# A change to a kernel

A Trainium2 kernel in raw Bass. Each change is traced through the code before it is run; then its result is given, and at the end why.

## The inputs

From the reference program:

~~~python
kernel_name = 'mk_sandwich_d1_jaxref_r8_4c7486'
_drawn_inputs = setup_inputs
def setup_inputs(seed: int=0):
    np.random.seed(seed)
    _w = jnp.asarray
    def _L0_attn_setup():
        import jax, jax.numpy as jnp
        import numpy as np
        Bsz, L, D, N = (2, 256, 128, 16)
        LN_EPS = 1e-05
        key = jax.random.key(seed)
        ks = jax.random.split(key, 5)
        A_log = -jnp.broadcast_to(jnp.log(jnp.arange(1, N + 1, dtype=jnp.float32))[None, :], (D, N))
        return {'x': jax.random.normal(ks[0], (Bsz, L, D), jnp.float32), 'W_dt': jax.random.normal(ks[1], (D, D), jnp.float32) * 0.02, 'b_dt': jnp.zeros((D,), jnp.float32), 'W_B': jax.random.normal(ks[2], (N, D), jnp.float32) * 0.02, 'W_C': jax.random.normal(ks[3], (N, D), jnp.float32) * 0.02, 'D_param': jnp.ones((D,), jnp.float32), 'A_log': A_log, 'gamma': jnp.ones((D,), jnp.float32), 'beta': jnp.zeros((D,), jnp.float32)}
    _L0_attn_in = _L0_attn_setup()
    def _L0_ffn_setup():
        import jax, jax.numpy as jnp
        import numpy as np
        B, S, D, H, E = (2, 256, 128, 512, 8)
        TOP_K = 2
        key = jax.random.key(seed)
        ks = jax.random.split(key, 5)
        scale = 0.02
        return {'x': jax.random.normal(ks[0], (B, S, D), dtype=jnp.float32), 'gate_w': jax.random.normal(ks[1], (D, E), dtype=jnp.float32) * scale, 'gate_b': jnp.zeros((E,), dtype=jnp.float32), 'w1': jax.random.normal(ks[2], (E, D, H), dtype=jnp.float32) * scale, 'b1': jnp.zeros((E, H), dtype=jnp.float32), 'w2': jax.random.normal(ks[3], (E, H, D), dtype=jnp.float32) * scale, 'b2': jnp.zeros((E, D), dtype=jnp.float32)}
    _L0_ffn_in = _L0_ffn_setup()
    _d = {'L0_attn_x': _L0_attn_in['x'], 'L0_attn_W_dt': _L0_attn_in['W_dt'], 'L0_attn_b_dt': _L0_attn_in['b_dt'], 'L0_attn_W_B': _L0_attn_in['W_B'], 'L0_attn_W_C': _L0_attn_in['W_C'], 'L0_attn_D_param': _L0_attn_in['D_param'], 'L0_attn_A_log': _L0_attn_in['A_log'], 'L0_attn_gamma': _L0_attn_in['gamma'], 'L0_attn_beta': _L0_attn_in['beta'], 'L0_ffn_gate_w': _L0_ffn_in['gate_w'], 'L0_ffn_gate_b': _L0_ffn_in['gate_b'], 'L0_ffn_w1': _L0_ffn_in['w1'], 'L0_ffn_b1': _L0_ffn_in['b1'], 'L0_ffn_w2': _L0_ffn_in['w2'], 'L0_ffn_b2': _L0_ffn_in['b2']}
    _x0 = _d['L0_attn_x']
    _d['L0_attn_x'] = jax.random.normal(jax.random.fold_in(jax.random.key(seed), 1), (8, 512, 128), dtype=_x0.dtype)
    del _x0
    return _d
def setup_inputs(seed=0):
    import zlib
    import numpy as np
    out = dict(_drawn_inputs(seed))
    spreads = {'L0_attn_b_dt': (0.0, 0.1),
     'L0_attn_D_param': (1.0, 0.2),
     'L0_attn_gamma': (1.0, 0.2),
     'L0_attn_beta': (0.0, 0.1),
     'L0_ffn_gate_b': (0.0, 0.1),
     'L0_ffn_b1': (0.0, 0.1),
     'L0_ffn_b2': (0.0, 0.1)}
    factors = {}
    for name, (base, spread) in spreads.items():
        noise = np.random.default_rng([zlib.crc32(name.encode()), seed]).standard_normal(out[name].shape)
        drawn = base * np.exp(spread * noise) if base else spread * noise
        out[name] = jnp.asarray(drawn.astype(out[name].dtype))
    for name, factor in factors.items():
        out[name] = (out[name] * factor).astype(out[name].dtype)
    return out
~~~

## The kernel

This version passes the check below. Parts that the changes do not touch are left out, as marked.

~~~python
from contextlib import ExitStack
import concourse.bass as bass
from concourse import mybir
F32 = mybir.dt.float32
F32R = mybir.dt.float32r
BF16 = mybir.dt.bfloat16
I32 = mybir.dt.int32
U32 = mybir.dt.uint32
ALU = mybir.AluOpType
ACT = mybir.ActivationFunctionType
AX = mybir.AxisListType
P = 128
EPS = 1e-5
SEQS, T, D, N = 8, 512, 128, 16
E, HID, TOPK = 8, 512, 2
K = T // P
HC = HID // P
PAIRS = N // 2
# ... lines 19 to 38 left out
NH = 3
NCH = 2
NA = 5
# ... lines 42 to 47 stand in the diff
NO = 3
WCOLS = HID + HC
TOP_LINKS, SECOND_LINKS, START_LINKS, SLOT_LINKS = 8, 6, 9, 4
def cut(size):
    return [(g, TILE0[g] + j, min(size, n - j)) for g, n in enumerate(TILES) for j in range(0, n, size)]
LOADS = cut(BATCH)
STORES = cut(OUTS)
LOAD_OF = {q + j: m for m, (_, q, n) in enumerate(LOADS) for j in range(n)}
FIRST_SENT = min(m for m, (g, _, _) in enumerate(LOADS) if g == SENT)
SENT_STORES = [m for m, (g, _, _) in enumerate(STORES) if g == SENT]
STORE_OF = {q + j: m for m, (_, q, n) in enumerate(STORES) for j in range(n)}
END = SEQS * PAIRS
COST = {
    "stats": 1.3, "shift_all": 0.3, "gx": 1.0, "drive": 0.62, "scan": 1.16, "y_stats": 1.3, "x1": 2.7, "x1_shift": 0.2,
    "gate_bias": 0.25, "gate_max": 0.6, "softmax": 2.3, "second": 2.1, "starts": 2.6, "slots": 1.7, "mix": 3.7,
# ... lines 63 to 69 stand in the diff
    "weights_2": 0.4, "clear": 0.4, "rows_out": 0.4, "b_spread": 0.4, "tile_weights": 0.6, "tile_load": 0.4, "tile_store": 0.4,
    "tile_send": 1.27, "yg_load": 0.8, "tile_ids": 0.2, "id_shift": 0.2,
    "store": 0.4,
}
LANDING = {"weights_2": 15.0, "clear": 16.0, "rows_out": 2.0, "spread": 5.5, "b_spread": 4.0, "tile_weights": 3.5, "tile_load": 2.8,
           "tile_store": 2.8, "store": 2.5, "scatter": 2.4, "gather": 2.4,
           "tile_send": 2.4, "yg_load": 3.0}
HOP = 0.18
WARM, WARM_UP, HEAD_WARM, TURN_WARM = 0.26, 16.0, 14, 2
BUSY_UNTIL = {"DVE": 6.1, "ACT": 6.4, "PE": 7.0, "POOL": 2.7, "SP": 8.5}
# ... lines 80 to 89 stand in the diff
def tasks(alone):
    todo = {}
    def at(urgency, kind, i, part, *after):
        todo[kind, i, part] = (urgency, [a for a in after if a in todo or a[1] >= 0])
    def scan_of(n):
# ... lines 95 to 100 stand in the diff
    for g in range(len(GROUPS)):
        at(2, "clear", g, 0, scan_of(PAIRS * FIRST[g] + 6))
    for b in range(1, SEQS):
        at(2.5, "stats", b, 0)
    at(0, "scales_all", 0, 0, *(("stats", b, 0) for b in range(1, SEQS)))
    at(16, "shift_all", 0, 0, ("scales_all", 0, 0))
    for b in range(SEQS):
        n0 = PAIRS * b
        due = scan_of(n0 - PAIRS)
        if b:
            at(3.5, "norm", b, 0, ("shift_all", 0, 0), due)
# ... lines 112 to 118 stand in the diff
        if b:
            at(0, "delta", b, 0, ("rows", b, 0))
        else:
# ... lines 122 to 139 stand in the diff
        at(7, "y_scale", b, 0, ("y_stats", b, 0))
        at(2, "x1", b, 0, ("y_scale", b, 0))
        at(0.5, "x1_scale", b, 0, ("x1", b, 0))
        at(8, "x1_shift", b, 0, ("x1_scale", b, 0))
        at(0, "x2", b, 0, ("x1_shift", b, 0), *(("scatter", b - NX2, r) for r in range(TOPK * K)))
        at(0, "gate_turn", b, 0, ("x2", b, 0))
        at(3, "gate_copy", b, 0, ("gate_turn", b, 0))
        at(1.5, "gate_logits", b, 0, ("gate_copy", b, 0))
        at(6.5, "gate_bias", b, 0, ("gate_logits", b, 0))
    for g in range(len(GROUPS)):
# ... lines 150 to 162 left out
        for m, (gg, q, n) in enumerate(LOADS):
            if gg == g:
                if g == SENT:
                    at(4.5, "tile_ids", m, 0, ("tile_load", m, 0))
                at(12, "tile_load", m, 0, ("tile_turn", m - NB, 0), *([("tile_ids", m - NB, 0)] if LOADS[m - NB][0] == SENT else []),
                   *(("scatter", b, r) for b in range(FIRST[g], LAST[g] + 1) for r in range(TOPK * K)))
                at(4.5, "tile_turn", m, 0, ("tile_load", m, 0), ("tile_copy", m - 1, 0))
                at(18.5, "tile_copy", m, 0, ("tile_turn", m, 0),
                   *([("tile_up", LOADS[m - NB][1] + LOADS[m - NB][2] - 1, 0)] if m >= NB else []))
# ... lines 172 to 180 stand in the diff
            if q == STORES[m][1] + STORES[m][2] - 1:
                kept = [("tile_send", STORES[m - NO][1] + j, 0) for j in range(STORES[m - NO][2])] if m - NO in SENT_STORES else [
                    ("tile_store", m - NO, 0)]
                at(5, "tile_keep", m, 0, ("tile_down", q, 0), *kept)
                if g == SENT:
                    for j in range(STORES[m][2]):
                        at(3, "tile_send", STORES[m][1] + j, 0, ("tile_keep", m, 0), ("tile_ids", LOAD_OF[STORES[m][1] + j], 0))
                else:
                    at(0.5, "tile_store", m, 0, ("tile_keep", m, 0))
        for b in range(FIRST[g], LAST[g] + 1):
# ... lines 191 to 194 left out
            for r in range(TOPK * K if g != SENT else 0):
                at(7.5, "gather", b, r, *([("weigh", END - 1, 0)] if b >= NYG else []),
                   *(("tile_store", m, 0) for m, (gg, _, _) in enumerate(STORES) if gg == g))
            at(3, "bias_mix", b, 0, ("weigh_copy", b, 0), ("store", b - NMIX, 0), ("slots", len(GROUPS) - 1, 0),
               *([("yg_load", b, 0)] if g == SENT else (("gather", b, r) for r in range(TOPK * K))))
            at(2, "mix", b, 0, ("bias_mix", b, 0), ("slots", len(GROUPS) - 1, 0))
            at(12, "mix_scale", b, 0, ("mix", b, 0))
            at(23, "mix_shift", b, 0, ("mix_scale", b, 0))
            at(7, "result", b, 0, ("mix_shift", b, 0))
# ... lines 204 to 210 stand in the diff
    for _ in range(2):
        steps = planned(alone)
        last = max(time for time, kind, i, _ in steps if kind == "scan") + COST["scan"]
        alone = 1 + max(i for time, kind, i, _ in steps if kind == "tile_up" and time < last)
    return planned(alone), alone
def paced(steps):
    scans = max(time for time, kind, _, _ in steps if kind == "scan")
    outs = sorted(time + COST[kind] for time, kind, _, _ in steps if kind == "tile_down")
    return {(kind, b, r): sum(out < time for out in outs) for time, kind, b, r in steps if kind in ROW_DMA and time > scans}
def planned(alone):
# ... lines 221 to 223 left out
    for key, (_, after) in todo.items():
# ... lines 225 to 230 left out
    misc_free = 0.0
# ... lines 232 to 248 left out
    while any(ready.values()):
# ... lines 250 to 261 left out
        while WARM_UP < free["PE"] < best[0] and scans_left and (y_open or not tiles_begun):
# ... lines 263 to 274 left out
        tiles_left -= key[0] == "tile_down"
        tiles_begun += key[0] == "tile_down"
# ... lines 277 to 283 left out
        if (key[0], key[1]) == misc_user:
            misc_user = None
            misc_free = free[engine] + HOP
# ... lines 287 to 289 left out
def program(nc, x, w_dt_t, w_bc_t, b_dt, d_param, a_log, gamma, beta, gate_w, gate_b, w1_rows, w2, b2, out):
# ... lines 291 to 294 left out
    rows_dram = [nc.dram_tensor(f"rows_dram{i}", [2 * N, T], F32, kind="Internal").ap() for i in range(2)]
    x_in = x.rearrange("b (k p) d -> b p k d", p=P)
    x_out = out.rearrange("b (k p) d -> b p k d", p=P)
    with ExitStack() as ctx:
        def sb(name, shape, dt=F32):
            return ctx.enter_context(nc.sbuf_tensor(name, shape, dt))
        def bank(name, n=1):
            return ctx.enter_context(nc.psum_tensor(name, [P, 512 * n], F32))
        ident = sb("ident", [P, P])
        ones = sb("ones", [P, P])
        before = sb("before", [P, P])
# ... lines 306 to 312 left out
        w_bc = sb("w_bc", [D, 2 * N])
        decay = sb("decay", [P, N])
# ... lines 315 to 332 left out
        u_t = sb("u_t", [D, 2, T])
        xa = sb("xa", [D, 2, T])
        sp_l = sb("sp_l", [D, T])
        sp_r = sb("sp_r", [D, T])
        dt = sb("dt", [D, 2, T])
# ... lines 338 to 343 stand in the diff
        st_y = sb("st_y", [P, K, 6])
        mv_y = sb("mv_y", [P, K, 2])
        lv_y = sb("lv_y", [P, K])
# ... lines 347 to 353 left out
        x2 = sb("x2", [P, NX2, K, D + 1])
# ... lines 355 to 394 left out
        hid_t = sb("hid_t", [P, NHT, HID])
# ... lines 396 to 404 left out
        u_ps = [bank(f"u_ps{i}") for i in range(NU)]
        gx_ps = bank("gx_ps")
        y_ps = bank("y_ps")
        misc = bank("misc")
        out_ps = bank("out_ps")
        hid_ps = [bank(f"hid_ps{i}") for i in range(NHID)]
        names = """pool_set dve_set small small_w small_a w2_in decay_exp decay_set zero_set stats moments logs scales
            x_shift normed normed_u turned_u skip_ready turned xa_ready rows_ps rows_ready z_ps sp_read sp_abs sp_exp sp_log
            dt_ready gx_ready decayed driven scanned weighed reduced y_stats y_mom y_log y_scale
            x1_ready x1_stats x1_mom x1_log x1_scale x1_shift x2_ready x2_turned x2_copied logits_ps logits_ready
# ... lines 415 to 421 stand in the diff
        b_loaded = [ctx.enter_context(nc.semaphore(f"b_loaded{i}")) for i in range(NBR)]
        c_loaded = [ctx.enter_context(nc.semaphore(f"c_loaded{i}")) for i in range(NC)]
        scattered = [ctx.enter_context(nc.semaphore(f"scattered{i}")) for i in range(NX2)]
# ... lines 425 to 433 left out
        def after(eng, sem, n):
            if n > 0:
                eng.wait_ge(sem, n)
# ... lines 437 to 442 left out
            return link
        def hidden(q):
            if q < alone:
# ... lines 446 to 451 stand in the diff
                    parts[kind](i, part)
        def yg(b):
            if b < NYG:
                return yg_first[:, b]
            i = b - NYG
            return c_rep[:].rearrange("p q n t -> p (q n t)")[:, i * TOPK * T:(i + 1) * TOPK * T].rearrange("p (r d) -> p r d", d=D)
# ... lines 458 to 472 left out
        def _(sp):
# ... lines 474 to 476 left out
            def clear(g, _):
                sp.wait_ge(s["zero_set"], 1)
                w = D + (g == SENT)
                sp.dma_start(slots_in[g].rearrange("(j p) d -> p j d", p=P),
                             zeros[:, None, 0:w].to_broadcast([P, TILES[g], w])).then_inc(zeroed[g], 16)
            def rows_out(b, _):
                sp.wait_ge(s["rows_ready"], b + 1)
                if b >= 2:
                    for i in range(NBR):
                        sp.wait_ge(b_loaded[i], 16 * (PAIRS // NBR) * (b - 1))
                    sp.wait_ge(c_loaded[NC - 1], 16 * (b - 1))
                sp.dma_start(rows_dram[b % 2], rows[:, b % 2]).then_inc(rows_stored[b % 2], 16)
            def b_spread(n, _):
# ... lines 490 to 499 stand in the diff
                after(sp, s["weighed"], PAIRS * (b - 1) + 2 * (q + 1))
                sp.dma_start(c_rep[:, q].rearrange("p n t -> p (n t)"),
                                    rows_dram[b % 2][N + CHUNK * q:N + CHUNK * (q + 1), :].rearrange("n t -> (n t)")[None, :]
                                    .to_broadcast([P, CHUNK * T])).then_inc(c_loaded[q], 16)
            def tile_weights(q, _):
                g = max(g for g in range(len(GROUPS)) if TILE0[g] <= q)
                if q == TILE0[g]:
                    sp.wait_ge(s["routed"], g + 1)
                    sp.wait_ge(s["dve_set"], 1)
                e = sp.value_load(expert[0:1, q:q + 1], min_val=0, max_val=E - 1)
                after(sp, s["hid_t_ready"], q - NW + 1)
                sp.dma_start(w_tile[:, q % NW], w1_rows[bass.ds(e, 1)].rearrange("e p c -> (e p) c")).then_inc(
                    w_loaded[q % NW], 16)
            def tile_load(m, _):
# ... lines 514 to 518 left out
                if m >= NB and LOADS[m - NB][0] == SENT:
                    sp.wait_ge(s["dst_ready"], m - NB - FIRST_SENT + 1)
# ... lines 521 to 523 left out
            def tile_store(m, _):
                g, q, n = STORES[m]
                sp.wait_ge(s["tile_copied"], m + 1)
# ... lines 527 to 529 left out
            def yg_load(b, _):
                for o in range(NO):
                    sp.wait_ge(sent[o], 16 * tiles_sent(o, len(STORES)))
                sp.wait_ge(s["weighed"], END)
# ... lines 534 to 537 left out
            def store(b, _):
                sp.wait_ge(s["out_ready"], b + 1)
                sp.dma_start(x_out[b], mix[:, b % NMIX]).then_inc(written[b % NMIX], 16)
            sp.dma_start(x1[:, 0:K], x_in[0]).then_inc(x_loaded[0], 16)
            for dst, src in ((w_bc[:], w_bc_t), (w_dt[:], w_dt_t)):
                sp.dma_start(dst, src).then_inc(s["small_w"], 16)
            for b in range(1, SEQS):
                sp.dma_start(x1[:, K * b:K * (b + 1)], x_in[b]).then_inc(x_loaded[b], 16)
            for dst, src in ((gate[:], gate_w), (b2_f[:], b2), (gate_bias[:], gate_b[None, :].to_broadcast([P, E]))):
                sp.dma_start(dst, src).then_inc(s["small"], 16)
            walk(dict(weights_2=weights_2, clear=clear, rows_out=rows_out, b_spread=b_spread, spread=spread, tile_weights=tile_weights,
                      tile_load=tile_load, tile_store=tile_store, yg_load=yg_load, store=store))
            for i in range(NMIX):
                sp.wait_ge(written[i], 16 * (SEQS // NMIX))
        @block.gpsimd
        def _(pool):
            def dt_add(b, _):
# ... lines 555 to 561 stand in the diff
                if r % 2 == 0:
                    pool.wait_ge(c_loaded[r // 2], 16 * (b + 1))
                after(pool, s["reduced"], n - NCH + 1)
                nc.gpsimd.tensor_tensor(ch[:, n % NCH], hs[:, n % NH],
                                        c_rep[:, r // 2, 2 * (r % 2):2 * (r % 2) + 2].rearrange("p n t -> p (n t)"),
                                        ALU.mult).then_inc(s["weighed"], 1)
            def tiles_out(b, r, kind):
                if pace.get((kind, b, r)):
                    pool.wait_ge(s["tile_out"], pace[kind, b, r])
            def scatter(b, r):
# ... lines 572 to 575 left out
                if g == SENT and r % K == 0:
                    pool.wait_ge(s["id_shifted"], b - FIRST[g] + 1) if r else pool.wait_ge(s["id_ready"], 1)
                tiles_out(b, r, "scatter")
                nc.gpsimd.indirect_dma_start(
                    out=slots_in[g], out_offset=bass.IndirectOffsetOnAxis(pos[:, r // K, K * b + r % K:K * b + r % K + 1], 0),
                    in_=x2[:, b % NX2, r % K, 0:D + (g == SENT)], in_offset=None).then_inc(scattered[b % NX2], 16)
            def gather(b, r):
# ... lines 583 to 587 left out
                tiles_out(b, r, "gather")
# ... lines 589 to 592 left out
            def tile_send(q, _):
                m = STORE_OF[q]
                pool.wait_ge(s["tile_copied"], m + 1)
                pool.wait_ge(s["dst_ready"], LOAD_OF[q] - FIRST_SENT + 1)
# ... lines 597 to 601 left out
            nc.gpsimd.memset(before[:], 1.0)
# ... lines 603 to 605 left out
            nc.gpsimd.iota(iota_ji[:], pattern=[[1, TM], [0, E]], base=0, channel_multiplier=0).then_inc(s["pool_set"], 1)
            pool.wait_ge(s["pool_set"], 1)
            nc.gpsimd.affine_select(out=ident[:], in_=ident[:], compare_op=ALU.not_equal, fill=1.0, base=0,
# ... lines 609 to 615 stand in the diff
                nc.scalar.activation(logs, src, ACT.Ln, bias=eps[:, 0:1]).then_inc(log_sem, 1)
                act.wait_ge(log_sem, n)
                nc.scalar.activation(dst, logs, ACT.Exp, scale=-0.5).then_inc(done, 1)
            def scales(lo, hi, n):
# ... lines 620 to 622 left out
                nc.scalar.activation(lv[:, 1, lo:hi], var, ACT.Ln, bias=eps[:, 1:2], scale=1.0 + EPS).then_inc(s["logs"], 1)
# ... lines 624 to 627 left out
            def norm(b, _):
                act.wait_ge(s["x_shift"], 2)
                after(act, s["turned"], b - 1)
                for k in range(K):
                    last = nc.scalar.activation(xn[:, b % 2, k], x1[:, K * b + k], ACT.Identity, bias=nb_x[:, 1, b, k:k + 1],
                                                scale=rs[:, 1, b, k:k + 1])
                last.then_inc(s["normed"], 1)
            def norm_u(b, _):
                after(act, s["turned_u"], b)
                for k in range(K):
                    last = nc.scalar.activation(xu[:, k], x1[:, K * b + k], ACT.Identity, bias=nb_x[:, 0, b, k:k + 1],
                                                scale=rs[:, 0, b, k:k + 1])
                last.then_inc(s["normed_u"], 1)
            def skip_copy(b, _):
                act.wait_ge(s["turned_u"], b + 1)
                after(act, s["reduced"], PAIRS * (b - 2) + 1)
                nc.scalar.activation(u_t[:, b % 2], misc[:], ACT.Identity, scale=skip[:, 0:1]).then_inc(s["skip_ready"], 1)
# ... lines 645 to 650 stand in the diff
                act.wait_ge(s["rows_ps"], b + 1)
                after(act, rows_stored[b % 2], 16 * (b // 2))
                nc.scalar.activation(rows[:, b % 2], misc[0:2 * N, :], ACT.Copy).then_inc(s["rows_ready"], 1)
            def softplus(b, _):
                act.wait_ge(s["z_ps"], b + 1)
                after(act, s["dt_ready"], b)
                z = misc if b else hid_ps[0]
                nc.scalar.activation(sp_l[:], z[:], ACT.Abs, bias=bdt[:, 0:1]).then_inc(s["sp_abs"], 1)
                nc.scalar.activation(sp_r[:], z[:], ACT.Relu, bias=bdt[:, 0:1]).then_inc(s["sp_read"], 1)
                act.wait_ge(s["sp_abs"], b + 1)
# ... lines 661 to 666 stand in the diff
                    act.wait_ge(s["dt_ready"], b + 1)
                    if b == 0:
                        act.wait_ge(s["decay_set"], 1)
                i = 2 * n + h
                after(act, s["scanned"], i - NA + 1)
                nc.scalar.activation(ab[:, i % NA], dt[:, b % 2], ACT.Exp,
                                     scale=decay[:, 2 * r + h:2 * r + h + 1]).then_inc(s["decayed"], 1)
            def y_scale(b, _):
                act.wait_ge(s["y_mom"], b + 1)
                rsqrt(mv_y[:, :, 1], lv_y[:], rs_y[:], s["y_log"], s["y_scale"], b + 1)
            def x1_scale(b, _):
                act.wait_ge(s["x1_mom"], b + 1)
                rsqrt(mv_1[:, :, 1], lv_1[:], rs_1[:], s["x1_log"], s["x1_scale"], b + 1)
            def x2_norm(b, _):
# ... lines 681 to 683 left out
                for k in range(K):
                    last = nc.scalar.activation(x2[:, b % NX2, k, 0:D], x1[:, K * b + k], ACT.Identity, bias=nb_1[:, k:k + 1],
                                                scale=rs_1[:, k:k + 1])
                last.then_inc(s["x2_ready"], 1)
            def gate_copy(b, _):
                act.wait_ge(s["x2_turned"], b + 1)
                after(act, s["logits_ps"], b)
                nc.scalar.activation(x2_t[:], misc[:], ACT.Copy).then_inc(s["x2_copied"], 1)
            def gate_exp(g, _):
# ... lines 693 to 695 left out
            def weigh_copy(b, _):
                act.wait_ge(s["g_turned"], b + 1)
                after(act, s["bias_ps"], b - 1)
                nc.scalar.activation(gt[:, b % 2], misc[0:E, :], ACT.Copy).then_inc(s["g_copied"], 1)
            def tile_copy(m, _):
                g, q, n = LOADS[m]
                act.wait_ge(s["tile_turned"], m + 1)
                if m >= NB:
                    act.wait_ge(s["tile_hid"], LOADS[m - NB][1] + LOADS[m - NB][2])
# ... lines 705 to 710 stand in the diff
                                                ACT.Relu, bias=w_tile[:, q % NW, HID + c:HID + c + 1])
                last.then_inc(s["hid_t_ready"], 1)
            def tile_keep(m, _):
                g, q, n = STORES[m]
                act.wait_ge(s["tile_out"], q + n)
                if m >= NO:
                    out_free(act, m - NO)
                nc.scalar.activation(ot[:, m % NO, 0:n * D], out_ps[:, 0:n * D], ACT.Copy).then_inc(s["tile_copied"], 1)
            def mix_scale(b, _):
                act.wait_ge(s["mix_mom"], b + 1)
                rsqrt(mv_m[:, :, 1], lv_m[:], rs_m[:], s["mix_log"], s["mix_scale"], b + 1)
            def result(b, _):
                act.wait_ge(s["mix_shift"], b + 1)
                for k in range(K):
                    last = nc.scalar.activation(mix[:, b % NMIX, k], mix[:, b % NMIX, k], ACT.Identity, bias=nb_f[:, k:k + 1],
                                                scale=rs_m[:, k:k + 1])
                last.then_inc(s["result_ready"], 1)
            act.preload_act_table_set("natural_log_exp_and_others")
            for dst, src in ((gam[:], gamma[:, None]), (bet[:], beta[:, None]), (decay[:], a_log), (bdt[:], b_dt[:, None]),
                             (skip[:], d_param[:, None])):
                act.dma_start(dst, src).then_inc(s["small_a"], 16)
            act.wait_ge(s["dve_set"], 1)
            scales(0, 1, 1)
            act.wait_ge(s["small_a"], 16 * 5)
# ... lines 735 to 741 stand in the diff
            def moments(src, st_, mv_, st_sem, mv_sem, n):
                for k in range(K):
                    last = nc.vector.bn_stats(out=st_[:, k, :], in_=src(k))
# ... lines 745 to 752 left out
            def shift_x(lo, hi, n):
                dve.wait_ge(s["scales"], n)
                for i in range(2):
                    last = nc.vector.scalar_tensor_tensor(out=nb_x[:, i, lo:hi], in0=mv[:, lo:hi, :, 0], scalar=-1.0,
                                                          in1=rs[:, i, lo:hi], op0=ALU.mult, op1=ALU.mult)
                last.then_inc(s["x_shift"], 1)
            def gx(b, _):
                if b == 0:
# ... lines 761 to 767 stand in the diff
                i = 2 * n + h
                if h == 0:
                    dve.wait_ge(b_loaded[n % NBR], 16 * (n // NBR + 1))
                if r == 0 and h == 0:
                    dve.wait_ge(s["gx_ready"], b + 1)
                after(dve, s["scanned"], i - NU + 1)
                nc.vector.tensor_tensor(u_ps[i % NU][:], b_rep[:, n % NBR, h], gx_ps[:], ALU.mult).then_inc(s["driven"], 1)
# ... lines 775 to 781 stand in the diff
                                             ALU.add).then_inc(s["scanned"], 1)
            def y_stats(b, _):
                dve.wait_ge(s["reduced"], PAIRS * (b + 1))
                moments(lambda k: y_ps[:, k * P:(k + 1) * P], st_y, mv_y, s["y_stats"], s["y_mom"], b + 1)
            def x1_sum(b, _):
                dve.wait_ge(s["y_scale"], b + 1)
                nc.vector.scalar_tensor_tensor(out=shift[:, K * b:K * (b + 1)], in0=mv_y[:, :, 0], scalar=-1.0, in1=rs_y[:],
                                               op0=ALU.mult, op1=ALU.mult)
                for k in range(K):
                    last = nc.vector.scalar_tensor_tensor(out=x1[:, K * b + k], in0=y_ps[:, k * P:(k + 1) * P], scalar=rs_y[:, k:k + 1],
# ... lines 792 to 795 left out
            def x1_shift(b, _):
                dve.wait_ge(s["x1_scale"], b + 1)
                nc.vector.scalar_tensor_tensor(out=nb_1[:], in0=mv_1[:, :, 0], scalar=-1.0, in1=rs_1[:],
                                               op0=ALU.mult, op1=ALU.mult).then_inc(s["x1_shift"], 1)
            def gate_bias_(b, _):
# ... lines 801 to 804 left out
                nc.vector.tensor_tensor(logit[:, at:at + K], misc[:, 0:K * E].rearrange("p (k e) -> p k e", k=K),
                                        gate_bias[:, None, :].to_broadcast([P, K, E]), ALU.add).then_inc(s["logits_ready"], 1)
# ... lines 807 to 830 left out
            def second(g, _):
# ... lines 832 to 840 left out
                nc.vector.tensor_tensor(chosen[:, k0:k0 + kk], prob[:, 0:kk], mask[:, 0:kk], ALU.mult).then_inc(s["chosen_ready"], 1)
# ... lines 842 to 861 left out
            def slots(g, _):
# ... lines 863 to 867 left out
                for c in range(TOPK):
                    last = nc.vector.tensor_tensor(pos_h[:, c, 0:kk], hot[:, c, 0:kk], pos_e[:, 0:kk], ALU.mult)
# ... lines 870 to 877 left out
            def mix_sum(b, _):
# ... lines 879 to 881 left out
                for k in range(K):
                    last = nc.vector.scalar_tensor_tensor(out=mix[:, b % NMIX, k], in0=yg(b)[:, k],
# ... lines 884 to 887 left out
                for k in range(K):
                    last = nc.vector.scalar_tensor_tensor(out=mix[:, b % NMIX, k], in0=yg(b)[:, K + k],
# ... lines 890 to 894 left out
            def mix_shift(b, _):
                dve.wait_ge(s["mix_scale"], b + 1)
                nc.vector.scalar_tensor_tensor(out=nb_m[:], in0=mv_m[:, :, 0], scalar=-1.0, in1=rs_m[:],
                                               op0=ALU.mult, op1=ALU.mult).then_inc(s["shift_half"], 1)
# ... lines 899 to 906 left out
            def id_shift(b, _):
                dve.wait_ge(scattered[b % NX2], 16 * (TOPK * K * (b // NX2) + K))
                nc.vector.tensor_scalar(ids(b), ids(b), float(SENT_ROWS), None, ALU.add).then_inc(s["id_shifted"], 1)
            def tile_ids(m, _):
# ... lines 911 to 913 left out
                nc.vector.tensor_tensor(dst[:, i:i + n], xt[:, m % NB, 0:n, D], spare[:, i:i + n], ALU.min).then_inc(s["dst_ready"], 1)
# ... lines 915 to 929 left out
            nc.vector.tensor_scalar(decay[:], decay[:], -1.0, None, ALU.mult).then_inc(s["decay_set"], 1)
# ... lines 931 to 938 left out
            nc.vector.tensor_copy(spare[:], spare_i[:]).then_inc(s["id_ready"], 1)
            walk(dict(stats=stats, shift_all=lambda _, __: shift_x(1, SEQS, 2),
                      gx=gx, drive=drive, scan=scan, y_stats=y_stats, x1=x1_sum, x1_shift=x1_shift, gate_bias=gate_bias_,
                      gate_max=gate_max, softmax=softmax, second=second, starts=starts, slots=slots, mix=mix_sum,
# ... lines 943 to 949 stand in the diff
            def misc_free(kind, n):
                if written_for:
                    last, count = written_for[-1]
                    for sem in misc_readers[last]:
                        pe.wait_ge(s[sem], count)
                written_for.append((kind, n))
            def turn_x(b, _):
                pe.wait_ge(s["normed"], b + 1)
                misc_free("turn", b + 1)
                for k in range(K):
                    last = nc.tensor.matmul(misc[:, k * P:(k + 1) * P], xn[:, b % 2, k], ident[:], start=True, stop=True,
                                            is_transpose=True)
                last.then_inc(s["turned"], 1)
            def turn_u(b, _):
                pe.wait_ge(s["normed_u"], b + 1)
                misc_free("turn_u", b + 1)
                for k in range(K):
                    last = nc.tensor.matmul(misc[:, k * P:(k + 1) * P], xu[:, k], ident[:], start=True, stop=True,
                                            is_transpose=True)
                last.then_inc(s["turned_u"], 1)
            def states(b, _):
                pe.wait_ge(s["xa_ready"], b + 1)
                misc_free("states", b + 1)
                nc.tensor.matmul(misc[0:2 * N, :], w_bc[:], xa[:, b % 2], start=True, stop=True).then_inc(s["rows_ps"], 1)
            def delta(b, _):
                if b:
# ... lines 976 to 981 stand in the diff
                    after(pe, s["x1_ready"], b)
                    nc.tensor.matmul(y_ps[:], none[0:1], none[0:1, 0:1].to_broadcast([1, T]), start=True, stop=False)
                    pe.wait_ge(s["skip_ready"], b + 1)
                    for k in range(K):
                        nc.tensor.matmul(y_ps[:, k * P:(k + 1) * P], u_t[:, b % 2, k * P:(k + 1) * P], ident[:], start=False,
                                         stop=False, is_transpose=True)
# ... lines 988 to 993 left out
            def gate_turn(b, _):
                pe.wait_ge(s["x2_ready"], b + 1)
                misc_free("gate_turn", b + 1)
                for k in range(K):
                    last = nc.tensor.matmul(misc[:, k * P:(k + 1) * P], x2[:, b % NX2, k, 0:D], ident[:], start=True, stop=True,
                                            is_transpose=True)
                last.then_inc(s["x2_turned"], 1)
            def gate_logits(b, _):
# ... lines 1002 to 1009 left out
            def count(g, _):
# ... lines 1011 to 1015 left out
                nc.tensor.matmul(misc[:, kk * E:2 * kk * E], ones[:], m, start=True, stop=True).then_inc(s["prefix_ready"], 1)
            def weigh_turn(b, _):
# ... lines 1018 to 1020 left out
                for k in range(K):
                    last = nc.tensor.matmul(misc[0:E, k * P:(k + 1) * P], chosen[:, K * b + k], ident[:], start=True, stop=True,
                                            is_transpose=True)
                last.then_inc(s["g_turned"], 1)
            def bias_mix(b, _):
# ... lines 1026 to 1030 left out
            def tile_turn(m, _):
                g, q, n = LOADS[m]
                pe.wait_ge(tile_loaded[m % NB], 16 * (m // NB + 1))
                misc_free("tile_turn", m + 1)
                for j in range(n):
                    last = nc.tensor.matmul(misc[:, j * P:(j + 1) * P], xt[:, m % NB, j, 0:D], ident[:], start=True, stop=True,
                                            is_transpose=True)
# ... lines 1038 to 1042 left out
            def tile_pick(q, _):
# ... lines 1044 to 1048 left out
            def tile_up(q, _):
# ... lines 1050 to 1054 left out
                if q >= alone:
                    pe.wait_ge(s["scanned"], 2 * END)
# ... lines 1057 to 1061 left out
            def tile_down(q, _):
# ... lines 1063 to 1066 left out
                    after(pe, s["tile_copied"], m)
# ... lines 1068 to 1071 left out
                last.then_inc(s["tile_out"], 1)
            pe.wait_ge(s["zero_set"], 1)
            for i in range(HEAD_WARM):
                warm(i, 0)
            pe.wait_ge(s["pool_set"], 2)
            turn_x(0, 0)
# ... lines 1078 to 1084 stand in the diff
    import numpy as np
    import concourse.bacc as bacc
    from concourse.bass_utils import run_bass_kernel_spmd
# ... lines 1088 to 1108 left out
    result = run_bass_kernel_spmd(nc, [arrays], core_ids=[0])
    return result.results[0]["out"]
~~~

## The check

Each version is built for the chip and then run in the instruction-level simulator with its race detector on. The run must end, and the outputs must be finite and agree with the reference within bounds. A version can fail by a data race, a semaphore race, a deadlock, NaN or inf, wrong values, a read of memory that it has not written, or a refusal by the build. The simulator fills memory that was never written with NaN and refuses most reads of bytes that still belong to an earlier tile.

## Change 1, to the kernel above

~~~diff
--- before.py
+++ after.py
@@ -42,6 +42,10 @@
 NU = 2
 NBR = 4
 NLATE = NU + 1
+TURNED_SEQS = 4
+TURNED = [b * PAIRS + r for b in range(TURNED_SEQS) for r in range(1, PAIRS)]
+TURN_NO = {n: j for j, n in enumerate(TURNED)}
+NSC = 3
 NHID = 2
 NHT = 3
 OUTS = 2
@@ -63,7 +67,7 @@
     "mix_shift": 0.4,
     "scales_all": 0.9, "norm": 1.6, "norm_u": 1.6, "skip_copy": 0.6, "channels": 0.7, "rows": 0.62, "spread": 0.4, "softplus": 2.7,
     "decay": 0.63, "y_scale": 0.6, "x1_scale": 0.6, "x2": 1.6, "gate_copy": 0.5, "gate_exp": 0.3, "weigh_copy": 0.5,
-    "mix_scale": 0.6, "result": 1.4, "tile_copy": 0.5, "tile_relu": 1.1, "tile_keep": 0.35,
+    "mix_scale": 0.6, "result": 1.4, "weigh_gx": 1.1, "b_copy": 0.3, "gx_copy": 1.3, "b_cols": 0.4, "gx_turn": 0.46, "u_turn": 0.46, "tile_copy": 0.5, "tile_relu": 1.1, "tile_keep": 0.35,
     "turn": 0.46, "turn_u": 0.46, "states": 0.9, "delta": 0.9, "reduce": 0.9, "gate_turn": 0.46, "gate_logits": 0.9,
     "count": 0.5, "weigh_turn": 0.46, "bias_mix": 0.9, "tile_turn": 0.46, "tile_pick": 0.05, "tile_up": 0.94, "tile_down": 0.94,
     "dt_add": 1.35, "norm_first": 0.9, "delta_first": 0.5, "dt_first": 0.65, "weigh": 2.4, "scatter": 1.27, "gather": 1.27, "add": 0.7,
@@ -80,10 +84,10 @@
 ROW_DMA, ROW_GAP = ("scatter", "gather", "tile_send"), 1.3
 ON = {
     "DVE": "norm_first dt_first stats shift_all gx drive scan y_stats x1 x1_shift gate_bias gate_max softmax second starts slots mix mix_shift add tile_ids id_shift",
-    "ACT": "scales_all norm norm_u skip_copy channels rows softplus decay y_scale x1_scale x2 gate_copy gate_exp weigh_copy "
+    "ACT": "scales_all norm norm_u skip_copy channels rows softplus decay y_scale x1_scale x2 weigh_gx b_copy gate_copy gate_exp weigh_copy "
            "mix_scale result tile_copy tile_relu tile_keep",
-    "PE": "turn turn_u states delta delta_first reduce gate_turn gate_logits count weigh_turn bias_mix tile_turn tile_pick tile_up tile_down",
-    "POOL": "dt_add weigh scatter gather tile_send",
+    "PE": "turn turn_u states b_cols gx_turn u_turn delta delta_first reduce gate_turn gate_logits count weigh_turn bias_mix tile_turn tile_pick tile_up tile_down",
+    "POOL": "gx_copy dt_add weigh scatter gather tile_send",
     "SP": "weights_2 clear rows_out b_spread spread tile_weights tile_load tile_store yg_load store",
 }
 ENGINE = {kind: engine for engine, kinds in ON.items() for kind in kinds.split()}
@@ -95,6 +99,8 @@
         return ("scan", n, 1)
     def dt_of(b):
         return ("dt_add" if b else "dt_first", b, 0)
+    def last_drive(n):
+        return ("drive", n, 0 if n in TURN_NO else 1)
     def before(n, h, far):
         return (2 * n + h - far) // 2, (2 * n + h - far) % 2
     at(9.5, "weights_2", 0, 0, scan_of(2 * PAIRS))
@@ -112,7 +118,7 @@
         else:
             at(0, "norm_first", 0, 0)
         at(0, "turn", b, 0, ("norm" if b else "norm_first", b, 0))
-        at(5, "channels", b, 0, ("turn", b, 0), ("gx", b - 2, 0))
+        at(5, "channels", b, 0, ("turn", b, 0), ("gx", b - 2, 0), *([("b_copy", b - 2, 0), ("gx_copy", b - 2, 0)] if b - 2 < TURNED_SEQS else []))
         at(2.5, "states", b, 0, ("channels", b, 0))
         at(5, "rows", b, 0, ("states", b, 0), ("rows_out", b - 2, 0))
         at(12.5, "rows_out", b, 0, ("rows", b, 0), ("b_spread", n0 - PAIRS - 1, 0), ("spread", b - 2, NC - 1))
@@ -122,18 +128,28 @@
             at(0, "delta_first", 0, 0, ("states", 0, 0))
         at(1.5, "softplus", b, 0, ("delta" if b else "delta_first", b, 0), *([dt_of(b - 1)] if b else []))
         at(0.5, *dt_of(b), ("softplus", b, 0), ("decay", n0 - PAIRS - 1, 1))
-        at(0, "gx", b, 0, dt_of(b), ("drive", n0 - 1, 1))
+        at(0, "gx", b, 0, dt_of(b), last_drive(n0 - 1))
+        if b < TURNED_SEQS:
+            at(1, "b_cols", b, 0, ("channels", b, 0))
+            at(5, "b_copy", b, 0, ("b_cols", b, 0), ("weigh_gx", n0 - 1, 1))
+            at(2, "gx_copy", b, 0, dt_of(b), ("gx_turn", b - 1, 0))
+            at(0, "gx_turn", b, 0, ("gx_copy", b, 0), ("weigh_gx", n0 - 1, 1))
         at(4, "norm_u", b, 0, ("turn_u", b - 1, 0), ("softplus", b, 0))
         at(1.5, "turn_u", b, 0, ("norm_u", b, 0), ("reduce", n0 - PAIRS - 1, 0))
         at(6.5, "skip_copy", b, 0, ("turn_u", b, 0), ("reduce", n0 - PAIRS - 1, 0))
         for q in range(NC):
             at(20, "spread", b, q, ("rows_out", b, 0), ("weigh", n0 - PAIRS + 2 * q + 1, 0))
         for n in range(n0, n0 + PAIRS):
-            at(7.5, "b_spread", n, 0, ("rows_out", b, 0), ("drive", n - NBR, 1))
+            at(7.5, "b_spread", n, 0, ("rows_out", b, 0), last_drive(n - NBR))
             for h in range(2):
-                at(16.5, "drive", n, h, ("b_spread", n, 0), ("gx", b, 0), ("scan", *before(n, h, NU)))
+                if h and n in TURN_NO:
+                    j = TURN_NO[n]
+                    at(6, "weigh_gx", n, h, ("gx_turn", b, 0), ("b_copy", b, 0), *([("u_turn", TURNED[j - NSC], 1)] if j >= NSC else []))
+                    at(1, "u_turn", n, h, ("weigh_gx", n, 1), ("scan", *before(n, h, NU)))
+                else:
+                    at(16.5, "drive", n, h, ("b_spread", n, 0), ("gx", b, 0), ("scan", *before(n, h, NU)))
                 at(1.5, "decay", n, h, dt_of(b), ("scan", *before(n, h, NA)))
-                at(8.5, "scan", n, h, ("drive", n, h), ("decay", n, h), ("weigh", n - NH, 0))
+                at(8.5, "scan", n, h, ("u_turn" if h and n in TURN_NO else "drive", n, h), ("decay", n, h), ("weigh", n - NH, 0))
             at(11.5, "weigh", n, 0, ("scan", n, 1), ("spread", b, n % PAIRS // 2), ("reduce", n - NCH, 0))
             at(2, "reduce", n, 0, ("weigh", n, 0), ("skip_copy", b, 0), ("x1", b - 1, 0))
         at(4, "y_stats", b, 0, ("reduce", n0 + PAIRS - 1, 0))
@@ -172,9 +188,9 @@
         for q in range(TILE0[g], TILE0[g + 1]):
             at(9, "tile_weights", q, 0, ("slots", g, 0), ("tile_relu", q - NW, 0))
             at(2, "tile_pick", q, 0, ("slots", g, 0), ("tile_turn", LOAD_OF[q], 0), ("tile_up", q - 1, 0))
-            at(12, "tile_up", q, 0, ("tile_copy", LOAD_OF[q], 0), ("tile_weights", q, 0), ("tile_up", q - 1, 0),
+            at(12, "tile_up", q, 0, ("tile_copy", LOAD_OF[q], 0), ("u_turn", TURNED[-1], 1), ("tile_weights", q, 0), ("tile_up", q - 1, 0),
                *((("tile_relu", q - NLATE - NHID, 0), scan_of(END - 1)) if q >= alone else (("tile_relu", q - NHID, 0),)))
-            at(10, "tile_relu", q, 0, ("tile_up", q, 0), ("tile_down", q - NHT, 0))
+            at(10, "tile_relu", q, 0, ("tile_up", q, 0), ("u_turn", TURNED[-1], 1), ("tile_down", q - NHT, 0))
             m = STORE_OF[q]
             at(7, "tile_down", q, 0, ("tile_relu", q, 0), ("tile_pick", q, 0), ("tile_keep", m - 1, 0), ("weights_2", 0, 0),
                ("tile_down", q - 1, 0))
@@ -204,7 +220,7 @@
             at(2.5, "add", b, 0, ("result", b, 0))
             at(12, "store", b, 0, ("add", b, 0))
     return todo
-MISC_USE = {"turn": "channels", "states": "rows", "delta": "softplus", "turn_u": "skip_copy", "gate_turn": "gate_copy",
+MISC_USE = {"b_cols": "b_copy", "turn": "channels", "states": "rows", "delta": "softplus", "turn_u": "skip_copy", "gate_turn": "gate_copy",
             "gate_logits": "gate_bias", "count": "starts", "weigh_turn": "weigh_copy", "bias_mix": "mix", "tile_turn": "tile_copy"}
 def order():
     alone = ALL_TILES
@@ -338,6 +354,8 @@
         rows = sb("rows", [2 * N, 2, T])
         b_rep = sb("b_rep", [P, NBR, 2, T])
         c_rep = sb("c_rep", [P, NC, CHUNK, T])
+        gx_s = sb("gx_s", [D, T])
+        b_t = sb("b_t", [P, K, N])
         ab = sb("ab", [P, NA, T])
         hs = sb("hs", [P, NH, 2 * T])
         ch = sb("ch", [P, NCH, 2 * T])
@@ -415,7 +433,7 @@
             max_ready route_max route_exp top_chain second_chain mask_ready prefix_ready start_chain prefix_used
             slot_chain routed chosen_ready g_turned g_copied bias_ps mix_half mix_ready mix_stats mix_mom mix_log
             mix_scale shift_half mix_shift result_ready out_ready tile_turned tile_ready tile_hid hid_t_ready
-            tile_out tile_copied id_ready id_shifted dst_ready""".split()
+            tile_out tile_copied b_cols b_copied gx_copied gx_turned u_weighed u_turned id_ready id_shifted dst_ready""".split()
         s = {n: ctx.enter_context(nc.semaphore(n)) for n in names}
         x_loaded = [ctx.enter_context(nc.semaphore(f"x_loaded{i}")) for i in range(SEQS)]
         rows_stored = [ctx.enter_context(nc.semaphore(f"rows_stored{i}")) for i in range(2)]
@@ -446,6 +464,8 @@
                 return hid_ps[q % NHID]
             free = u_ps + [gx_ps] + [hid_ps[(alone + i) % NHID] for i in range(NHID)]
             return free[(q - alone) % len(free)]
+        def drives(n, h):
+            return 2 * n + h + 1 - sum(m < n or m == n and h == 1 for m in TURNED)
         def walk(parts):
             for _, kind, i, part in steps:
                 if kind in parts:
@@ -490,10 +510,12 @@
                 b, r = n // PAIRS, n % PAIRS
                 if r == 0:
                     sp.wait_ge(rows_stored[b % 2], 16 * (b // 2 + 1))
-                after(sp, s["driven"], 2 * (n - NBR + 1))
-                sp.dma_start(b_rep[:, n % NBR].rearrange("p n t -> p (n t)"),
-                             rows_dram[b % 2][2 * r:2 * r + 2, :].rearrange("n t -> (n t)")[None, :]
-                             .to_broadcast([P, 2 * T])).then_inc(b_loaded[n % NBR], 16)
+                if n >= NBR:
+                    sp.wait_ge(s["driven"], drives(n - NBR, 1))
+                m = 1 if n in TURN_NO else 2
+                sp.dma_start(b_rep[:, n % NBR, 0:m].rearrange("p n t -> p (n t)"),
+                             rows_dram[b % 2][2 * r:2 * r + m, :].rearrange("n t -> (n t)")[None, :]
+                             .to_broadcast([P, m * T])).then_inc(b_loaded[n % NBR], 16)
             def spread(b, q):
                 if q == 0:
                     sp.wait_ge(rows_stored[b % 2], 16 * (b // 2 + 1))
@@ -555,7 +577,12 @@
                 pool.wait_ge(s["sp_log"], b + 1)
                 after(pool, s["decayed"], N * (b - 1))
                 after(pool, s["gx_ready"], b - 1)
+                after(pool, s["gx_copied"], min(b - 1, TURNED_SEQS))
                 nc.gpsimd.tensor_tensor(dt[:, b % 2], sp_l[:], sp_r[:], ALU.add).then_inc(s["dt_ready"], 1)
+            def gx_copy(b, _):
+                pool.wait_ge(s["dt_ready"], b + 1)
+                after(pool, s["gx_turned"], b)
+                nc.gpsimd.tensor_tensor(gx_s[:], dt[:, b % 2], xa[:, b % 2], ALU.mult).then_inc(s["gx_copied"], 1)
             def weigh(n, _):
                 b, r = n // PAIRS, n % PAIRS
                 pool.wait_ge(s["scanned"], 2 * n + 2)
@@ -609,7 +636,7 @@
                                     pattern=[[-1, P]], channel_multiplier=1)
             nc.gpsimd.affine_select(out=before[:], in_=before[:], compare_op=ALU.is_gt, fill=0.0, base=0,
                                     pattern=[[1, P]], channel_multiplier=-1).then_inc(s["pool_set"], 1)
-            walk(dict(dt_add=dt_add, weigh=weigh, scatter=scatter, gather=gather, tile_send=tile_send))
+            walk(dict(dt_add=dt_add, gx_copy=gx_copy, weigh=weigh, scatter=scatter, gather=gather, tile_send=tile_send))
         @block.scalar
         def _(act):
             def rsqrt(src, logs, dst, log_sem, done, n):
@@ -645,6 +672,7 @@
             def channels(b, _):
                 act.wait_ge(s["turned"], b + 1)
                 after(act, s["gx_ready"], b - 1)
+                after(act, s["gx_copied"], min(b - 1, TURNED_SEQS))
                 nc.scalar.activation(xa[:, b % 2], misc[:], ACT.Identity, bias=bet[:, 0:1],
                                      scale=gam[:, 0:1]).then_inc(s["xa_ready"], 1)
             def rows_copy(b, _):
@@ -661,6 +689,20 @@
                 nc.scalar.activation(sp_l[:], sp_l[:], ACT.Exp, scale=-1.0).then_inc(s["sp_exp"], 1)
                 act.wait_ge(s["sp_exp"], b + 1)
                 nc.scalar.activation(sp_l[:], sp_l[:], ACT.Ln, bias=ones[:, 0:1]).then_inc(s["sp_log"], 1)
+            def b_copy(b, _):
+                act.wait_ge(s["b_cols"], b + 1)
+                after(act, s["u_weighed"], sum(m < PAIRS * b for m in TURNED))
+                nc.scalar.activation(b_t[:], misc[:, 0:K * N].rearrange("p (k n) -> p k n", k=K), ACT.Copy).then_inc(s["b_copied"], 1)
+            def weigh_gx(n, h):
+                b, r = n // PAIRS, n % PAIRS
+                j = TURN_NO[n]
+                act.wait_ge(s["gx_turned"], b + 1)
+                act.wait_ge(s["b_copied"], b + 1)
+                after(act, s["u_turned"], j - NSC + 1)
+                for k in range(K):
+                    last = nc.scalar.activation(hid_t[:, j % NSC, k * P:(k + 1) * P], hid_ps[1][:, k * P:(k + 1) * P], ACT.Identity,
+                                                scale=b_t[:, k, 2 * r + h:2 * r + h + 1])
+                last.then_inc(s["u_weighed"], 1)
             def decay_(n, h):
                 b, r = n // PAIRS, n % PAIRS
                 if r == 0 and h == 0:
@@ -705,6 +747,8 @@
                 nc.scalar.activation(xt_t[:, m % NB, 0:n * P], misc[:, 0:n * P], ACT.Copy).then_inc(s["tile_ready"], 1)
             def tile_relu(q, _):
                 act.wait_ge(s["tile_hid"], q + 1)
+                if q == 0:
+                    act.wait_ge(s["u_turned"], len(TURNED))
                 after(act, s["tile_out"], q - NHT + 1)
                 for c in range(HC):
                     last = nc.scalar.activation(hid_t[:, q % NHT, c * P:(c + 1) * P], hidden(q)[:, c * P:(c + 1) * P],
@@ -735,7 +779,7 @@
             nc.scalar.activation(decay[:], decay[:], ACT.Exp).then_inc(s["decay_exp"], 1)
             walk(dict(scales_all=lambda _, __: scales(1, SEQS, 2), norm=norm, norm_u=norm_u, skip_copy=skip_copy, channels=channels, rows=rows_copy,
                       softplus=softplus, decay=decay_, y_scale=y_scale, x1_scale=x1_scale, x2=x2_norm,
-                      gate_copy=gate_copy, gate_exp=gate_exp, weigh_copy=weigh_copy, tile_copy=tile_copy,
+                      b_copy=b_copy, weigh_gx=weigh_gx, gate_copy=gate_copy, gate_exp=gate_exp, weigh_copy=weigh_copy, tile_copy=tile_copy,
                       tile_relu=tile_relu, tile_keep=tile_keep, mix_scale=mix_scale, result=result))
         @block.vector
         def _(dve):
@@ -761,7 +805,8 @@
                     dve.wait_ge(s["sp_log"], 1)
                     nc.vector.tensor_tensor(dt[:, 0], sp_l[:], sp_r[:], ALU.add).then_inc(s["dt_ready"], 1)
                 dve.wait_ge(s["dt_ready"], b + 1)
-                after(dve, s["driven"], N * b)
+                if b:
+                    dve.wait_ge(s["driven"], drives(PAIRS * b - 1, 1))
                 nc.vector.tensor_tensor(gx_ps[:], dt[:, b % 2], xa[:, b % 2], ALU.mult).then_inc(s["gx_ready"], 1)
             def drive(n, h):
                 b, r = n // PAIRS, n % PAIRS
@@ -775,7 +820,10 @@
             def scan(n, h):
                 i = 2 * n + h
                 dve.wait_ge(s["decayed"], i + 1)
-                dve.wait_ge(s["driven"], i + 1)
+                if h and n in TURN_NO:
+                    dve.wait_ge(s["u_turned"], TURN_NO[n] + 1)
+                else:
+                    dve.wait_ge(s["driven"], drives(n, h))
                 if h == 0:
                     after(dve, s["weighed"], n - NH + 1)
                 nc.vector.tensor_tensor_scan(hs[:, n % NH, h * T:(h + 1) * T], ab[:, i % NA], u_ps[i % NU][:], 0.0, ALU.mult,
@@ -943,7 +991,7 @@
                       mix_shift=mix_shift, add=add, tile_ids=tile_ids, id_shift=id_shift))
         @block.tensor
         def _(pe):
-            misc_readers = {"turn": ("xa_ready",), "states": ("rows_ready",), "delta": ("sp_read",),
+            misc_readers = {"b_cols": ("b_copied",), "turn": ("xa_ready",), "states": ("rows_ready",), "delta": ("sp_read",),
                             "gate_turn": ("x2_copied",), "gate_logits": ("logits_ready",), "count": ("prefix_used",),
                             "weigh_turn": ("g_copied",), "bias_mix": ("mix_half",), "tile_turn": ("tile_ready",), "turn_u": ("skip_ready",)}
             written_for = []
@@ -976,6 +1024,28 @@
                     misc_free("delta", b + 1)
                 z = misc if b else hid_ps[0]
                 nc.tensor.matmul(z[:], w_dt[:], xa[:, b % 2], start=True, stop=True).then_inc(s["z_ps"], 1)
+            def b_cols(b, _):
+                pe.wait_ge(s["xa_ready"], b + 1)
+                misc_free("b_cols", b + 1)
+                for k in range(K):
+                    last = nc.tensor.matmul(misc[:, k * N:(k + 1) * N], xa[:, b % 2, k * P:(k + 1) * P], w_bc[:, 0:N], start=True,
+                                            stop=True)
+                last.then_inc(s["b_cols"], 1)
+            def gx_turn(b, _):
+                pe.wait_ge(s["gx_copied"], b + 1)
+                after(pe, s["u_weighed"], sum(m < PAIRS * b for m in TURNED))
+                for k in range(K):
+                    last = nc.tensor.matmul(hid_ps[1][:, k * P:(k + 1) * P], gx_s[:, k * P:(k + 1) * P], ident[:], start=True, stop=True,
+                                            is_transpose=True)
+                last.then_inc(s["gx_turned"], 1)
+            def u_turn(n, h):
+                j, i = TURN_NO[n], 2 * n + h
+                pe.wait_ge(s["u_weighed"], j + 1)
+                after(pe, s["scanned"], i - NU + 1)
+                for k in range(K):
+                    last = nc.tensor.matmul(u_ps[i % NU][:, k * P:(k + 1) * P], hid_t[:, j % NSC, k * P:(k + 1) * P], ident[:],
+                                            start=True, stop=True, is_transpose=True)
+                last.then_inc(s["u_turned"], 1)
             def reduce(n, _):
                 b, r = n // PAIRS, n % PAIRS
                 if r == 0:
@@ -1078,7 +1148,7 @@
             for i in range(TURN_WARM):
                 warm(i, 0)
             pe.wait_ge(s["small_w"], 16 * 2)
-            walk(dict(turn=lambda b, r: turn_x(b, r) if b else None, delta_first=delta, turn_u=turn_u, states=states, delta=delta, reduce=reduce,
+            walk(dict(turn=lambda b, r: turn_x(b, r) if b else None, delta_first=delta, turn_u=turn_u, states=states, b_cols=b_cols, gx_turn=gx_turn, u_turn=u_turn, delta=delta, reduce=reduce,
                       gate_turn=gate_turn, gate_logits=gate_logits, count=count, weigh_turn=weigh_turn, bias_mix=bias_mix,
                       warm=warm, tile_turn=tile_turn, tile_pick=tile_pick, tile_up=tile_up, tile_down=tile_down))
 def kernel(**inputs):
~~~

### Trace

1. The hunks in order.
   - Constants: TURNED holds n = 1..7, 9..15, 17..23, 25..31 (28 entries), TURN_NO numbers them, NSC = 3.
   - COST, ON: six new kinds, namely weigh_gx and b_copy (ACT), gx_copy (POOL), b_cols, gx_turn and u_turn (PE).
   - `tasks`: drive(n,1) is replaced by weigh_gx and u_turn for turned n, with new edges on channels, gx, b_spread, tile_up and tile_relu.
   - MISC_USE: b_cols -> b_copy on bank `misc`.
   - SBUF: `gx_s` [128,512] and `b_t` [128,4,16], 2048 + 256 bytes per partition.
   - Semaphores: six more. Helper: `drives`.
   - SP: b_spread loads one row for turned n and waits on `drives`.
   - POOL: dt_add gains a wait; gx_copy is new.
   - ACT: channels gains a wait; b_copy and weigh_gx are new; tile_relu(0) gains a wait.
   - DVE: gx and scan waits change.
   - PE: b_cols into `misc`, gx_turn into `hid_ps[1]`, u_turn into `u_ps[1]`.

2. Arithmetic. b_cols computes `xa[:, b % 2, k*P:(k+1)*P]` transposed times `w_bc[:, 0:N]`, giving [time, state] at columns 16k..16k+15. `states` uses the same w_bc, and its rows are copied without bias, so b_t holds the B values that b_rep broadcast. gx_turn makes chunk k [time, channel]; weigh_gx scales each time row by `b_t[:, k, 2r+h]`; u_turn transposes back to [channel, time]. That is B·gx, as the removed drive produced. hid_t has HID = 512 = K·P columns in fp32, and fp32 transposes into fp32 banks already occur in turn_x. Every column is overwritten, so no stale accumulation survives. Values agree.

3. Operand rules. gx_copy on POOL reads dt and xa and writes gx_s, all SBUF; the Trainium skill's PSUM page bars GpSimd from PSUM, and none is touched. b_copy and weigh_gx read PSUM on ACT, weigh_gx with [P,1] scales. All matmuls write one bank. Legal.

4. Count of `driven`. Is `drives` right? n=0: drives(0,1)=2. n=1: drives(1,0)=3 and drives(1,1)=4-1=3, matching two drives plus drive(1,0). n=7: 16-7=9, the value gx(1) awaits. n=8: drives(8,0)=17-7=10 and drives(8,1)=11. n=63: 128-28=100, and 128-28 drives are issued. The b_spread wait for n=4 is drives(0,1)=2, and for n=5 drives(1,1)=3, so a b_rep slot is free when refilled. The unloaded second half is read by no turned drive. b_loaded still gets one 16 per n, so rows_out counts stand.

5. u_ps. Turned writes have i = 2n+1, always u_ps[1]. u_turn waits scanned >= i-1, covering scan i-2, the last reader of that bank. For n=1, i=3: scanned >= 2. The scan waits u_turned >= TURN_NO+1: 1 for n=1, 28 for n=31. drive(8,1), i=17, waits scanned >= 16, past scan(7,1), which itself awaited u_turn(7). No two engines meet in that bank.

6. hid_t and hid_ps[1]. weigh_gx j writes slot j%3 after u_turned >= j-2, so u_turn(j-3) has read. gx_turn(b) waits u_weighed >= 7b, past every reader of the previous sequence. b_copy waits the same before rewriting b_t. delta_first uses hid_ps[0], a different bank. tile_up comes after the last u_turn in PE order, and u_turn waited u_weighed 28; tile_relu(0) waits u_turned 28. The bank written by `warm` is in a left-out line, so it is not judged.

7. xa, dt and gx_s. channels(b) rewrites xa[b%2]. Its readers are gx(b-2), closed by gx_ready b-1; gx_copy(b-2), closed by gx_copied min(b-1,4), which is 1 at b=2 and 4 at b=5..7; and b_cols(b-2). For the last, b_copy(b-2) stands earlier in ACT's list by the edge and itself waited b_cols >= b-1, so the PE read is over. dt_add has the same gx_copied wait. gx_s is rewritten only after gx_turned >= b. Each read has a semaphore behind it.

8. Missing plan edge? dt_add(b) waits gx_copied b-1 but the plan gives no edge to gx_copy(b-2), and both run on POOL. dt_add(b) needs decay(8b-9,1), hence scan(8b-11,0), hence weigh(8b-14), hence scan(8b-14,1). That n has r=2 in sequence b-2, so for b-2 < 4 it needs gx_turn(b-2) and therefore gx_copy(b-2). The order is implied.

9. Bank misc held too long? b_copy(b) needs weigh_gx(8b-1), so b_cols(b) may hold misc while turn_u(b-1) is outstanding. weigh_gx(8b-1) needs u_turn(8b-4), scan(8b-5,1), weigh(8b-8), reduce(8b-10). That reduce belongs to sequence b-2 and needs skip_copy(b-2). channels(b) follows a scan opening sequence b-1, which needs weigh(8b-11) and reduce(8b-13), so skip_copy(b-2) is already done. skip_copy(b-1) is absent from the chain. A stall is possible, a cycle is not. misc_free then waits b_copied >= b+1, so the next writer is safe.

10. Scan order. Could scan(n,1) be placed before scan(n,0), as u_turn is on PE? Only h=0 carries `after(dve, s["weighed"], n - NH + 1)`, and `scanned` is a count. u_turn(n,1) needs scan(n-1,1), then a PE step of 0.46 and two hops. drive(n,0) needs only scan(n-1,0), gx(b) and b_spread, so perhaps it usually precedes scan(n-1,1) and scan(n,0) can begin at once. A late weigh(n-3) holds both scans equally, a tie between two drives that existed before. The selection lines are left out, so this stays a risk without a printed failure.

11. weigh_gx order: three become ready together after gx_turn and are inserted in n order, like decay. Later ones are chained by u_turn(j-3). tile_up merely starts later, after sequence 3; nothing in TURNED depends on a tile.

12. Space: 2304 bytes more; the total cannot be formed from the printed lines.

13. Weighing: no fault follows from the printed lines. The riskiest new access is weigh_gx into hid_t slots shared with tile_relu, closed by `after(act, s["u_turned"], j - NSC + 1)` and `act.wait_ge(s["u_turned"], len(TURNED))`. The residual risk is the planner's scan order, then space. The forecast is a pass.

Verdict before the run: it passes the check (chance of passing: 77 in 100).

### Result

The version failed with a data race.

~~~text
RaceCondition: Single-core race (core 0)
WRITE(hs) without proper synchronization with prior op READ(hs) which is Pool instruction #35, but this WRITE is only synchronized with Pool instructions through #34.
Prior Instruction I-1948 :  PL TensorTensor wait:S[reduced]>=15 out=[dt.float32@ch_set:[[2048, 128], [1, 1024]]] in=[dt.float32@hs_set+1024:[[3072, 128], [1, 1024]], dt.float32@c_rep_set:[[8192, 128], [1, 1024]]] op=AluOpType.mult  update:S[weighed]++1
Current Instruction I-4748 : DVE TensorScalarPtr wait:S[u_turned]>=17 out=[dt.float32@hs_set+1536:[[3072, 128], [1, 512]]] in=[dt.float32@ab_set+2048:[[2560, 128], [1, 512]], 0, dt.float32@u_ps1_set:[[512, 128], [1, 512]]] op0=AluOpType.mult reverse0=False op1=AluOpType.add reverse1=False apply_transpose=False is_tensor_scalar_addr=False is_scalar_tensor_tensor=True is_tensor_tensor_scan=True negate_second_output=False  update:S[scanned]++1
~~~

## Trying a fix

Step 10: `u_turned` >= 17 marks scan(19,1), placed before scan(19,0), whose `weighed` >= 17 wait guards hs offset 1024, read by weigh(16) (`reduced` >= 15). A repair can keep scans in index order; an edge also protects every `scanned` count, unlike one extra wait.

~~~diff
--- before.py
+++ after.py
@@ -150,5 +150,6 @@
                     at(16.5, "drive", n, h, ("b_spread", n, 0), ("gx", b, 0), ("scan", *before(n, h, NU)))
                 at(1.5, "decay", n, h, dt_of(b), ("scan", *before(n, h, NA)))
-                at(8.5, "scan", n, h, ("u_turn" if h and n in TURN_NO else "drive", n, h), ("decay", n, h), ("weigh", n - NH, 0))
+                at(8.5, "scan", n, h, ("u_turn" if h and n in TURN_NO else "drive", n, h), ("decay", n, h), ("weigh", n - NH, 0),
+                   ("scan", *before(n, h, 1)))
             at(11.5, "weigh", n, 0, ("scan", n, 1), ("spread", b, n % PAIRS // 2), ("reduce", n - NCH, 0))
             at(2, "reduce", n, 0, ("weigh", n, 0), ("skip_copy", b, 0), ("x1", b - 1, 0))
~~~

Each scan now follows the scan one index earlier, so scan(19,0) waits for weigh(16) before scan(19,1) writes hs, and scan(20,0) cannot overtake scan(19,1). The edge points backwards in index, so it adds no cycle by itself, and it adds no semaphore or space. The changed plan may expose another fault, likely in the left-out selection or `warm` lines. A pass is more likely than not. Chance of passing: 82 in 100.

The patched version passed the check.

The run confirms that fixing the scan order closes the reported race and exposes no other fault under the check; it was not run on a chip. The patch cures the fault: the wait in the first half now precedes both halves, and the counts name the scans they assume. It gives up only the planner's freedom to take a ready scan early. Which `scanned` counts needed the chain was not tested alone.

## Why change 1 failed

A wait carried by one half guards the other only while the DVE's FIFO queue holds them in that order, as `if h == 0:` shows. Before the change no edge ordered them either; likely both drives being on DVE, with drive(n,0) ready first, did. The Trainium skill's overview calls unsynchronised sharing of memory a real hazard, so a chip could overwrite bytes that Pool still reads (not run).

The trace in hindsight. Step 10 asked the right question and answered it on a false ground, leaving it as a mere risk. "A late weigh(n-3) holds both scans equally" is true of the plan's edge, but in the program only h=0 waits. "usually precedes" is no order: the `at(8.5, "scan", ...)` line had no edge between the halves, and u_turn runs on another engine. The printed `at` edges and the `if h == 0:` line showed that the swap was allowed and unguarded, so step 13's "no fault follows from the printed lines" was too strong, and the riskiest access was the write of `hs`, not the one into hid_t. Step 7's list of `xa` readers also leaves out `states` and `delta`; that did no harm here.

Step 5 has the same gap: it read scanned >= i-1 as naming particular scans, when the counter only names a number of them. If scan(n,0) went before scan(n-1,1), 2n increments would not cover the last reader of `u_ps[1]` (not run). decay's count has it too: with the halves of 19 swapped, decay i=43 waits for 39, which scan(19,1) can supply before scan(19,0) has read `ab` slot 3 (not run). The chain in the patched version removes both. Step 4 reads `driven` in the same way: no printed edge puts drive(0,1) before drive(1,0), and the patch adds none, so that order still rests on the left-out selection lines. Recounting the numbers of steps 4, 8 and 9 finds no error.

To carry over. When a planner orders the instructions of an engine, check that every wait carried by only one of them, and every counter that assumes their order, still holds in each order that the edges allow. Moving the input of one of a pair to another engine is a time to check again.
